# A change to a kernel

A Trainium2 kernel in raw Bass. Each change is traced through the code before it is run; then its result is given, and at the end why.

## The inputs

From the reference program:

~~~python
kernel_name = 'mk_flamingo_gated_d1_seqx_r8_426a03'
~~~

The reference program's inputs, by name, type and shape:

~~~text
x: float32 [8, 128, 128]
ctx_1024: float32 [8, 128, 128]
fside_Bx1xSxS2_0: float32 [8, 1, 128, 128]
g_xattn: float32 [1]
g_ffn: float32 [1]
L0_xattn_Wq: float32 [1024, 128]
L0_xattn_Wk: float32 [1024, 128]
L0_xattn_Wv: float32 [1024, 128]
L0_xattn_Wo: float32 [128, 1024]
L0_ffn_shared_gate: float32 [256, 128]
L0_ffn_shared_up: float32 [256, 128]
L0_ffn_shared_down: float32 [128, 256]
L0_ffn_gate_w: float32 [8, 128, 256]
L0_ffn_up_w: float32 [8, 128, 256]
L0_ffn_down_w: float32 [8, 256, 128]
L0_ffn_router_w: float32 [8, 128]
L0_ffn_routing_bias: float32 [8]
~~~

## The kernel

This version passes the check below. Parts that the changes do not touch are left out, as marked.

~~~python
from contextlib import ExitStack
from itertools import islice
import concourse.bass as bass
from concourse import mybir
ALU = mybir.AluOpType
ACT = mybir.ActivationFunctionType
F32 = mybir.dt.float32
F32R = mybir.dt.float32r
I32 = mybir.dt.int32
AX = mybir.AxisListType.X
P = 128
B = 8
HEADS = 16
DK = 64
INNER = HEADS * DK
CHUNKS = INNER // P
PAIRS = B // 2
GROUPS = 2 * B
E_ROUTED = 8
EXPERTS = E_ROUTED + 1
I_FFN = 256
EPS = 1e-5
HUGE = 3.0e38
PROJ_USES = 6
XT_USES = 2
LN2_STEPS = 10
SEED = float(0x5EF759DF - (1 << 30))
NEWTON = 3
WARM_UP = 3
def build(nc, x, ctxT, mask, wqT, wkT, wvT, woT, gu, down, routerT, rows, ident, out):
    with ExitStack() as stack:
        def sb(name, shape, dt=F32):
            return stack.enter_context(nc.sbuf_tensor(name, shape, dt))
        def bank(name):
            return stack.enter_context(nc.psum_tensor(name, [P, 512], F32))
        def sem(name):
            return stack.enter_context(nc.semaphore(name))
# ... lines 38 to 40 left out
        tanh_g = sb("tanh_g", [P, 2])
# ... lines 42 to 45 left out
        router_sb = sb("router_sb", [P, E_ROUTED])
# ... lines 47 to 49 left out
        x_sb = sb("x_sb", [P, B, P])
# ... lines 51 to 71 left out
        xn2T = sb("xn2T", [P, B * P])
        xn2T_hi, xn2T_lo = sb("xn2T_hi", [P, B * P], F32R), sb("xn2T_lo", [P, B * P], F32R)
# ... lines 74 to 76 left out
        down_sb = [sb(f"down{i}", [P, 2, P]) for i in range(2)]
        silu_sb = sb("silu_sb", [P, 2, 512])
        h_sb = sb("h_sb", [P, 2, 2, 512])
# ... lines 80 to 82 left out
        w_all = sb("w_all", [P, EXPERTS, B])
        w_col = [sb(f"w_col{i}", [P, B]) for i in range(2)]
        s_bank = [bank("s_even"), bank("s_odd")]
        pt_bank = [bank("pt0"), bank("pt1")]
        proj_bank = {"q": bank("proj_q"), "k": bank("proj_k")}
        o_bank = bank("o_bank")
        misc = bank("misc")
        g_bank, u_bank = [s_bank[0], pt_bank[0]], [s_bank[1], pt_bank[1]]
        d_bank = [proj_bank["q"], proj_bank["k"]]
        in_x0, in_x, in_ctx0, in_ctx = sem("in_x0"), sem("in_x"), sem("in_ctx0"), sem("in_ctx")
        in_w = {n: [sem(f"in_w{n}0"), sem(f"in_w{n}1")] for n in "qkv"}
        in_wo, in_ident, in_rows, in_router = sem("in_wo"), sem("in_ident"), sem("in_rows"), sem("in_router")
        in_mask = [sem("in_mask0"), sem("in_mask1")]
        in_gu = [sem("in_gu0"), sem("in_gu1")]
        in_down = [sem("in_down0"), sem("in_down1")]
        out_sem = sem("out_sem")
        tanh_ready = sem("tanh_ready")
        whi_ready = {n: sem(f"w{n}hi_ready") for n in "qkv"}
        wlo_ready = {n: [sem(f"w{n}lo_ready{i}") for i in range(2)] for n in "qkv"}
# ... lines 102 to 105 left out
        xn2_ready = sem("xn2_ready")
        xthi_ready = sem("xthi_ready")
        cvhi_ready, cvlo_ready = sem("cvhi_ready"), sem("cvlo_ready")
        misc_done, misc_free = sem("misc_done"), sem("misc_free")
        warm_ready = sem("warm_ready")
        q_done, q_free = sem("q_done"), sem("q_free")
        k_done, k_free = sem("k_done"), sem("k_free")
        s_done, ttr_done = sem("s_done"), sem("ttr_done")
        exp_done, rinv_ready, norm_done = sem("exp_done"), sem("rinv_ready"), sem("norm_done")
        t_done = sem("t_done")
        pt0_free, pt1_free = sem("pt0_free"), sem("pt1_free")
        o_done, ot_ready = sem("o_done"), sem("ot_ready")
        xn2t_ready, xn2hi_ready = sem("xn2t_ready"), sem("xn2hi_ready")
        carrier_ready = sem("carrier_ready")
        guhi_ready, gulo_ready = sem("guhi_ready"), sem("gulo_ready")
        gu_done, silu_done, h_done = sem("gu_done"), sem("silu_done"), sem("h_done")
        d_done, acc_done = sem("d_done"), sem("acc_done")
        wcol_ready = sem("wcol_ready")
        r_done, z_ready, ez_ready = sem("r_done"), sem("z_ready"), sem("ez_ready")
        route_step, shared_ready = sem("route_step"), sem("shared_ready")
        block = stack.enter_context(nc.Block())
        @block.sync
        def _(sp):
            def load_w(name, src, half):
                cols = slice(half * 512, (half + 1) * 512)
                sp.dma_start(w_raw[name][:, cols], src[:, cols]).then_inc(in_w[name][half], 16)
            load_w("k", wkT, 0)
            sp.dma_start(ctx_sb[:, 0:2 * P], ctxT[:, 0:2 * P]).then_inc(in_ctx0, 16)
            sp.dma_start(x_sb[:, 0:2, :], x[:, 0:2, :]).then_inc(in_x0, 16)
            load_w("k", wkT, 1)
            load_w("q", wqT, 0)
            load_w("q", wqT, 1)
            sp.dma_start(x_sb[:, 2:B, :], x[:, 2:B, :]).then_inc(in_x, 16)
            sp.dma_start(mask_sb[0][:], mask[0]).then_inc(in_mask[0], 16)
            load_w("v", wvT, 0)
            load_w("v", wvT, 1)
            sp.dma_start(ctx_sb[:, 2 * P:], ctxT[:, 2 * P:]).then_inc(in_ctx, 16)
            sp.dma_start(mask_sb[1][:], mask[1]).then_inc(in_mask[1], 16)
            sp.dma_start(wo_sb[:], woT).then_inc(in_wo, 16)
            sp.dma_start(router_sb[:], routerT).then_inc(in_router, 16)
            for e in range(2):
                sp.dma_start(gu_raw[e][:], gu[e]).then_inc(in_gu[e], 16)
                sp.dma_start(down_sb[e][:], down[e]).then_inc(in_down[e], 16)
            with sp.Fori(1, PAIRS) as p:
                for i in range(2):
                    sp.wait_ge(ttr_done, HEADS * (2 * p + i - 1))
                    sp.dma_start(mask_sb[i][:], mask[bass.ds(2 * p + i, 1)].rearrange("o q k -> (o q) k")).then_inc(in_mask[i], 16)
            def load_expert(e, i):
                sp.wait_ge(gulo_ready, e - 1)
                sp.dma_start(gu_raw[i][:], gu[bass.ds(e, 1)].rearrange("o h i -> (o h) i")).then_inc(in_gu[i], 16)
                sp.wait_ge(d_done, 2 * (e - 1))
                sp.dma_start(down_sb[i][:], down[bass.ds(e, 1)].rearrange("o i c h -> (o i) c h")).then_inc(in_down[i], 16)
            with sp.Fori(1, EXPERTS // 2) as q:
                load_expert(2 * q, 0)
                load_expert(2 * q + 1, 1)
            load_expert(EXPERTS - 1, 0)
            for half in range(2):
                sp.wait_ge(acc_done, 2 * (EXPERTS - 1) + half + 1)
                tiles = slice(half * B // 2, (half + 1) * B // 2)
                sp.dma_start(out[:, tiles, :], x_sb[:, tiles, :]).then_inc(out_sem, 16)
            sp.wait_ge(out_sem, 32)
        @block.tensor
        def _(pe):
            def three_pass(dst, a_hi, a_lo, b_hi, b_lo):
                pe.matmul(dst, a_hi, b_hi, start=True, stop=False)
                pe.matmul(dst, a_lo, b_hi, start=False, stop=False)
                return pe.matmul(dst, a_hi, b_lo, start=False, stop=True)
            def xn_transposes(batches, bank):
                for i, b in enumerate(batches):
                    mm = pe.transpose(bank[:, i * P:(i + 1) * P], xn[:, b, :], ident_sb[:])
                mm.then_inc(misc_done, 1)
            def project_unit(name, cols, u, at, done):
                hi, lo = (xT_hi, xT_lo) if name == "q" else (ck_hi, ck_lo)
                for c in (2 * u, 2 * u + 1):
                    w = slice(c * P, (c + 1) * P)
                    mm = three_pass(at[:, (c % 2) * 2 * P:(c % 2 + 1) * 2 * P], w_hi[name][:, w], w_lo[name][:, w],
                                    hi[:, cols], lo[:, cols])
                mm.then_inc(done, 1)
            def project(pair, u, name):
                free, done = (q_free, q_done) if name == "q" else (k_free, k_done)
                pe.wait_ge(free, PROJ_USES * pair + u)
                project_unit(name, bass.ds(pair * 2 * P, 2 * P), u, proj_bank[name], done)
            def project_v(pair, i):
                tok = slice(i * P, (i + 1) * P)
                pe.wait_ge(cvlo_ready, pair + 1)
                for half, (name, free, done) in enumerate((("q", q_free, q_done), ("k", k_free, k_done))):
                    pe.wait_ge(free, PROJ_USES * pair + 4 + i)
                    cols = slice(half * 512, (half + 1) * 512)
                    three_pass(proj_bank[name][:], cv_hi[:, tok], cv_lo[:, tok], w_hi["v"][:, cols],
                               w_lo["v"][:, cols]).then_inc(done, 1)
            def scores(g, pair, r, units=None):
                i, half = r // 2, r % 2
                q_units, k_units = units or (2 * half + 2, 2 * half + 2)
                pe.wait_ge(q_free, PROJ_USES * pair + q_units)
                pe.wait_ge(k_free, PROJ_USES * pair + k_units)
                if not (isinstance(g, int) and g == 0):
                    pe.wait_ge(ttr_done, 8 * g)
                for j in range(4):
                    for odd in range(2):
                        rows = slice(DK * odd, DK * (odd + 1))
                        mm = pe.matmul(s_bank[odd][:, j * P:(j + 1) * P], qT[rows, 4 * half + j, i * P:(i + 1) * P],
                                       kT[rows, 4 * half + j, i * P:(i + 1) * P], start=True, stop=True)
                mm.then_inc(s_done, 1)
            def transposes(g, r):
                for u, free in enumerate((pt0_free, pt1_free)):
                    pe.wait_ge(norm_done, 2 * g + u + 1)
                    if not (isinstance(g, int) and g == 0):
                        pe.wait_ge(free, g)
                    for j in range(4):
                        mm = pe.transpose(pt_bank[u][:, j * P:(j + 1) * P], probs[:, r, 4 * u + j, :], ident_sb[:])
                    mm.then_inc(t_done, 1)
            def values(g, pair, r):
                i, half = r // 2, r % 2
                pe.wait_ge(q_free, PROJ_USES * pair + 5 + i)
                pe.wait_ge(k_free, PROJ_USES * pair + 5 + i)
                pe.wait_ge(pt0_free, g + 1)
                pe.wait_ge(pt1_free, g + 1)
                if not (isinstance(g, int) and g == 0):
                    pe.wait_ge(ot_ready, g)
                for j in range(4):
                    for odd in range(2):
                        h = 8 * half + 2 * j + odd
                        mm = pe.matmul(o_bank[DK * odd:DK * (odd + 1), j * P:(j + 1) * P],
                                       v_sb[i][:, h * DK:(h + 1) * DK], probsT[:, half, 2 * j + odd, :],
                                       start=True, stop=True)
                mm.then_inc(o_done, 1)
            def out_project(b, use):
                pe.wait_ge(ot_ready, 2 * b + 2)
                pe.wait_ge(misc_free, use)
                for c in range(CHUNKS):
                    mm = pe.matmul(misc[:, 0:P], oT[:, c // 4, c % 4, :], wo_sb[:, c, :],
                                   start=(c == 0), stop=(c == CHUNKS - 1))
                mm.then_inc(misc_done, 1)
            def xn2_transposes(batches, use):
                pe.wait_ge(xn2_ready, batches[-1] + 1)
                pe.wait_ge(misc_free, use)
                xn_transposes(batches, misc)
            pe.wait_ge(warm_ready, 1)
            for _ in range(WARM_UP):
                pe.matmul(misc[:], warm[:, 0:P], warm[:], start=True, stop=True)
            first = slice(0, 2 * P)
            pe.wait_ge(cklo_ready, 1)
            pe.wait_ge(wlo_ready["k"][0], 1)
            project_unit("k", first, 0, proj_bank["k"], k_done)
            project_unit("k", first, 1, proj_bank["q"], q_done)
            pe.wait_ge(in_ident, 16)
            pe.wait_ge(xn_ready, 2)
            xn_transposes(range(2), misc)
            pe.wait_ge(wlo_ready["k"][1], 1)
            pe.wait_ge(k_free, 1)
            project_unit("k", first, 2, proj_bank["k"], k_done)
            pe.wait_ge(wlo_ready["q"][0], 1)
            pe.wait_ge(misc_free, 1)
            pe.wait_ge(q_free, 1)
            project_unit("q", first, 0, proj_bank["q"], q_done)
            pe.wait_ge(k_free, 2)
            project_unit("q", first, 1, proj_bank["k"], k_done)
            pe.wait_ge(q_free, 2)
            project_unit("k", first, 3, proj_bank["q"], q_done)
            pe.wait_ge(wlo_ready["q"][1], 1)
            pe.wait_ge(k_free, 3)
            project_unit("q", first, 2, proj_bank["k"], k_done)
            scores(0, 0, 0, units=(2, 3))
# ... lines 269 to 307 left out
                out_project(2 * p + 1, use + 1)
                scores(g + 6, p + 1, 2)
                project_v(p + 1, 1)
                values(g + 4, p + 1, 0)
            def gate_up(n, i, half, c):
                tok = slice(half * 512, (half + 1) * 512)
                for dst, at in ((g_bank[c], c * P), (u_bank[c], I_FFN + c * P)):
                    mm = three_pass(dst[:], gu_hi[i][:, at:at + P], gu_lo[i][:, at:at + P], xn2T_hi[:, tok], xn2T_lo[:, tok])
                mm.then_inc(gu_done, 1)
            def down_step(j, i, half):
                pe.wait_ge(h_done, 2 * j + 2)
                for t in range(4):
                    for c in range(2):
                        mm = pe.matmul(d_bank[half][:, t * P:(t + 1) * P], h_sb[:, half, c, t * P:(t + 1) * P],
                                       down_sb[i][:, c, :], start=(c == 0), stop=(c == 1))
                mm.then_inc(d_done, 1)
            last = PAIRS - 1
            use = XT_USES + B - 1
            transposes(13, 1)
            scores(15, last, 3)
            values(13, last, 1)
            xn2_transposes(range(4), use)
            transposes(14, 2)
            out_project(B - 2, use + 1)
            values(14, last, 2)
            transposes(15, 3)
            xn2_transposes(range(4, B - 1), use + 2)
            values(15, last, 3)
            pe.wait_ge(gulo_ready, 1)
            pe.wait_ge(ttr_done, 8 * GROUPS)
            gate_up(0, 0, 0, 0)
            out_project(B - 1, use + 3)
            gate_up(1, 0, 0, 1)
            pe.wait_ge(in_down[0], 16)
            down_step(0, 0, 0)
            xn2_transposes(range(B - 1, B), use + 4)
            pe.wait_ge(h_done, 1)
            pe.wait_ge(misc_free, use + 5)
            pe.wait_ge(in_router, 16)
            for t in range(B):
                mm = pe.matmul(misc[:, t * E_ROUTED:(t + 1) * E_ROUTED], xn2T[:, t * P:(t + 1) * P], router_sb[:],
                               start=True, stop=True)
            mm.then_inc(r_done, 1)
            gate_up(2, 0, 1, 0)
            pe.wait_ge(h_done, 2)
            gate_up(3, 0, 1, 1)
            with pe.Fori(0, E_ROUTED // 2) as q:
                for s in range(4):
                    j = 4 * q + 2 + s
                    i = (s // 2 + 1) % 2
                    if s % 2 == 0:
                        pe.wait_ge(gulo_ready, 2 * q + 2 + s // 2)
                    for c in range(2):
                        pe.wait_ge(h_done, 2 * j + c - 1)
                        gate_up(2 * j + c, i, s % 2, c)
                    if s % 2 == 1:
                        pe.wait_ge(in_down[i], 16 * (q + 1 if i else q + 2))
                    pe.wait_ge(acc_done, j - 1)
                    down_step(j - 1, i if s % 2 else 1 - i, 1 - s % 2)
            pe.wait_ge(acc_done, 2 * EXPERTS - 2)
            down_step(2 * EXPERTS - 1, 0, 1)
        @block.scalar
        def _(act):
            act.wait_ge(warm_ready, 1)
            act.activation(act_scratch[:], warm[:, 0:1], ACT.Exp)
            def split_hi(name, half):
                act.wait_ge(in_w[name][half], 16)
                cols = slice(half * 512, (half + 1) * 512)
                act.copy(w_hi[name][:, cols], w_raw[name][:, cols]).then_inc(whi_ready[name], 1)
            def xT_hi_part(n, batches, bank):
                act.wait_ge(misc_done, n)
                act.copy(xT_hi[:, batches[0] * P:(batches[-1] + 1) * P], bank[:, 0:len(batches) * P]).then_inc(xthi_ready, 1)
            def copy_q(pair, u):
                act.wait_ge(q_done, PROJ_USES * pair + u + 1)
                act.copy(qT[:, 2 * u:2 * u + 2, :].rearrange("p c t -> p (c t)"), proj_bank["q"][:]).then_inc(q_free, 1)
            def copy_v(pair, i):
                act.wait_ge(q_done, PROJ_USES * pair + 5 + i)
                act.copy(v_sb[i][:, 0:512], proj_bank["q"][:]).then_inc(q_free, 1)
            def exps(g, r, u):
                for l in range(4 * u, 4 * u + 4):
                    act.wait_ge(ttr_done, 8 * g + l + 1)
                    e = act.activation(probs[:, r, l, :], probs[:, r, l, :], ACT.Exp, bias=negmax[:, r, l:l + 1],
                                       scale=-1.0, accum_out=rowsum[:, r, l:l + 1])
                e.then_inc(exp_done, 1)
            def copy_pt(g, r):
                act.wait_ge(t_done, 2 * g + 1)
                act.copy(probsT[:, r % 2, 0:4, :].rearrange("p h q -> p (h q)"), pt_bank[0][:]).then_inc(pt0_free, 1)
            def copy_xn2T(batches, use):
                act.wait_ge(misc_done, use + 1)
                cols, n = slice(batches[0] * P, (batches[-1] + 1) * P), len(batches) * P
                act.copy(xn2T_hi[:, cols], misc[:, 0:n]).then_inc(xn2hi_ready, 1)
                act.copy(xn2T[:, cols], misc[:, 0:n]).then_inc(xn2t_ready, 1)
            split_hi("k", 0)
            act.wait_ge(in_ctx0, 16)
            act.copy(ck_hi[:, 0:2 * P], ctx_sb[:, 0:2 * P]).then_inc(ckhi_ready, 1)
            split_hi("k", 1)
            split_hi("q", 0)
            split_hi("q", 1)
            def copy_first(dst, u, n):
                act.wait_ge(q_done, n)
                act.copy(dst[:, 2 * u:2 * u + 2, :].rearrange("p c t -> p (c t)"), proj_bank["q"][:]).then_inc(q_free, 1)
            copy_first(kT, 1, 1)
            xT_hi_part(1, range(2), misc)
# ... lines 411 to 413 left out
            copy_first(kT, 3, 3)
            act.wait_ge(in_rows, 16)
            act.activation(tanh_g[:], gates, ACT.Tanh).then_inc(tanh_ready, 1)
            copy_first(qT, 3, 4)
            exps(0, 0, 0)
# ... lines 419 to 445 left out
                copy_pt(g + 4, 0)
                exps(g + 6, 2, 0)
                copy_v(p + 1, 1)
                exps(g + 6, 2, 1)
            def silu(n, c):
                act.wait_ge(gu_done, n + 1)
                act.activation(silu_sb[:, c, :], g_bank[c][:], ACT.Silu).then_inc(silu_done, 1)
            use = XT_USES + B - 1
            copy_pt(13, 1)
            exps(15, 3, 0)
            exps(15, 3, 1)
            copy_xn2T(range(4), use)
            copy_pt(14, 2)
            copy_pt(15, 3)
            copy_xn2T(range(4, B - 1), use + 2)
            silu(0, 0)
            silu(1, 1)
            copy_xn2T(range(B - 1, B), use + 4)
            silu(2, 0)
            silu(3, 1)
            act.wait_ge(z_ready, 1)
            act.activation(ez[:], z[:], ACT.Exp, scale=-1.0).then_inc(ez_ready, 1)
            with act.Fori(0, E_ROUTED // 2) as q:
                for s in range(4):
                    for c in range(2):
                        silu(8 * q + 4 + 2 * s + c, c)
        @block.vector
        def _(dve):
            def carry_wait(column):
                dve.memset(carrier[:, column:column + 1], 0.0)
            def norm1_steps(tiles, n):
                a, b = tiles[0], tiles[-1] + 1
                var, sq, y = half_var[:, a:b], square[:, a:b], rstd[:, a:b]
                for t in tiles:
                    dve.bn_stats(stats[:, t, :], x_sb[:, t, :]).then_inc(ln1_step, 1)
                    yield
                n += b - a
# ... lines 483 to 487 left out
                dve.wait_ge(ln1_step, n)
                dve.tensor_scalar(var, moments[:, a:b, 1], EPS, -0.5, ALU.add, ALU.mult).then_inc(ln1_step, 1)
                yield
                dve.wait_ge(ln1_step, n + 1)
                dve.tensor_scalar(y.bitcast(I32), var.bitcast(I32), -0.5, SEED, ALU.mult, ALU.add).then_inc(ln1_step, 1)
                yield
                n += 2
# ... lines 495 to 510 left out
            def split_lo(name, half):
                dve.wait_ge(whi_ready[name], half + 1)
                cols = slice(half * 512, (half + 1) * 512)
                dve.tensor_tensor(w_lo[name][:, cols], w_raw[name][:, cols], w_hi[name][:, cols].bitcast(F32),
                                  ALU.subtract).then_inc(wlo_ready[name][half], 1)
            def xT_lo_part(n, batches, bank):
                dve.wait_ge(xthi_ready, n)
                cols = slice(batches[0] * P, (batches[-1] + 1) * P)
                dve.tensor_tensor(xT_lo[:, cols], bank[:, 0:len(batches) * P], xT_hi[:, cols].bitcast(F32),
                                  ALU.subtract).then_inc(misc_free, 1)
            def copy_k(pair, u):
                dve.wait_ge(k_done, PROJ_USES * pair + u + 1)
                dve.tensor_copy(kT[:, 2 * u:2 * u + 2, :].rearrange("p c t -> p (c t)"), proj_bank["k"][:]).then_inc(k_free, 1)
            def copy_v(pair, i):
                dve.wait_ge(k_done, PROJ_USES * pair + 5 + i)
                dve.tensor_copy(v_sb[i][:, 512:], proj_bank["k"][:]).then_inc(k_free, 1)
            def mask_max(g, b2, r, between=iter(())):
                dve.wait_ge(s_done, g + 1)
                dve.wait_ge(in_mask[r // 2], 16 * (b2 + 1))
                carry_wait(0)
                for l in range(8):
                    dve.tensor_tensor_reduce(probs[:, r, l, :], s_bank[l % 2][:, (l // 2) * P:(l // 2 + 1) * P],
                                             mask_sb[r // 2][:], -1.0, HUGE, ALU.add, ALU.min,
                                             negmax[:, r, l:l + 1]).then_inc(ttr_done, 1)
                    next(between, None)
            def recips(g, r, quads=(0, 1)):
                for u in quads:
                    dve.wait_ge(exp_done, 2 * g + u + 1)
                    dve.reciprocal(rinv[:, r, 4 * u:4 * u + 4], rowsum[:, r, 4 * u:4 * u + 4]).then_inc(rinv_ready, 1)
            def copy_pt(g, r):
                dve.wait_ge(t_done, 2 * g + 2)
                dve.tensor_copy(probsT[:, r % 2, 4:8, :].rearrange("p h q -> p (h q)"), pt_bank[1][:]).then_inc(pt1_free, 1)
            def copy_o(g, r):
                dve.wait_ge(o_done, g + 1)
                dve.tensor_copy(oT[:, r % 2, :, :].rearrange("p c q -> p (c q)"), o_bank[:]).then_inc(ot_ready, 1)
            def x_of(b):
                return x_sb[:, bass.ds(b, 1), :].rearrange("p o d -> p (o d)")
            def add_attention(b, use):
                dve.wait_ge(misc_done, use + 1)
                dve.scalar_tensor_tensor(x_of(b), misc[:, 0:P], tanh_g[:, 0:1], x_of(b), ALU.mult, ALU.add).then_inc(misc_free, 1)
            def norm2_steps(b, use):
                n = LN2_STEPS * b
                dve.wait_ge(misc_free, use + 1)
                carry_wait(1)
                dve.bn_stats(stats2[:], x_of(b)).then_inc(ln2_step, 1)
                yield
                dve.wait_ge(ln2_step, n + 1)
                carry_wait(1)
                dve.bn_aggr(moments2[:], stats2[:]).then_inc(ln2_step, 1)
                yield
                dve.wait_ge(ln2_step, n + 2)
                dve.tensor_scalar(half_var2[:], moments2[:, 1:2], EPS, -0.5, ALU.add, ALU.mult).then_inc(ln2_step, 1)
                yield
                dve.wait_ge(ln2_step, n + 3)
                dve.tensor_scalar(rstd2[:].bitcast(I32), half_var2[:].bitcast(I32), -0.5, SEED, ALU.mult,
                                  ALU.add).then_inc(ln2_step, 1)
                yield
                for k in range(NEWTON):
                    dve.wait_ge(ln2_step, n + 4 + 2 * k)
                    dve.tensor_scalar(square2[:], rstd2[:], rstd2[:], half_var2[:], ALU.mult, ALU.mult).then_inc(ln2_step, 1)
                    yield
                    dve.wait_ge(ln2_step, n + 5 + 2 * k)
                    dve.scalar_tensor_tensor(rstd2[:], square2[:], 1.5, rstd2[:], ALU.add, ALU.mult).then_inc(ln2_step, 1)
                    yield
                dve.wait_ge(ln2_step, n + LN2_STEPS)
                xn_b = xn[:, bass.ds(b, 1), :].rearrange("p o d -> p (o d)")
                dve.tensor_scalar(xn_b, x_of(b), moments2[:, 0:1], rstd2[:], ALU.subtract, ALU.mult).then_inc(xn2_ready, 1)
                yield
            def run(steps, count):
                for _ in range(count):
                    next(steps, None)
            def finish(steps):
                for _ in steps:
                    pass
            def xn2T_lo_part(n, batches):
                dve.wait_ge(xn2hi_ready, n)
                dve.wait_ge(xn2t_ready, n)
                cols = slice(batches[0] * P, (batches[-1] + 1) * P)
                dve.tensor_tensor(xn2T_lo[:, cols], misc[:, 0:len(batches) * P], xn2T_hi[:, cols].bitcast(F32),
                                  ALU.subtract).then_inc(misc_free, 1)
            def copy_first(dst, u, n):
                dve.wait_ge(k_done, n)
                dve.tensor_copy(dst[:, 2 * u:2 * u + 2, :].rearrange("p c t -> p (c t)"), proj_bank["k"][:]).then_inc(k_free, 1)
            dve.memset(warm[:], 0.0).then_inc(warm_ready, 1)
            split_lo("k", 0)
            dve.wait_ge(ckhi_ready, 1)
            dve.tensor_tensor(ck_lo[:, 0:2 * P], ctx_sb[:, 0:2 * P], ck_hi[:, 0:2 * P].bitcast(F32),
                              ALU.subtract).then_inc(cklo_ready, 1)
# ... lines 599 to 627 left out
            with dve.Fori(0, PAIRS - 1) as p:
# ... lines 629 to 661 left out
                finish(steps)
            def hidden(n, half, c):
                dve.wait_ge(silu_done, n + 1)
                dve.tensor_tensor(h_sb[:, half, c, :], silu_sb[:, c, :], u_bank[c][:], ALU.mult).then_inc(h_done, 1)
            def column(e, i):
                dve.tensor_copy(w_col[i][:], w_all[:, bass.ds(e, 1), :].rearrange("p o t -> p (o t)")).then_inc(wcol_ready, 1)
            def add_expert(j, e, i, half):
                dve.wait_ge(d_done, j + 1)
                dve.wait_ge(wcol_ready, e + 1)
                if not (isinstance(j, int) and j < 2):
                    dve.wait_ge(acc_done, j - 1)
                for t in range(4):
                    tile = 4 * half + t
                    a = dve.scalar_tensor_tensor(x_sb[:, tile, :], d_bank[half][:, t * P:(t + 1) * P],
                                                 w_col[i][:, tile:tile + 1], x_sb[:, tile, :], ALU.mult, ALU.add)
                a.then_inc(acc_done, 1)
            use = XT_USES + B - 1
            copy_pt(13, 1)
            mask_max(15, PAIRS - 1, 3)
            copy_o(13, 1)
            recips(15, 3)
            xn2T_lo_part(1, range(4))
            copy_pt(14, 2)
            add_attention(B - 2, use + 1)
            steps = norm2_steps(B - 2, use + 1)
            run(steps, 2)
            copy_o(14, 2)
            run(steps, 4)
            finish(steps)
            copy_pt(15, 3)
            copy_o(15, 3)
            xn2T_lo_part(2, range(4, B - 1))
            dve.tensor_copy(w_all[:, 0, :], tanh_g[:, 1:2].to_broadcast([P, B])).then_inc(shared_ready, 1)
            dve.wait_ge(shared_ready, 1)
            column(0, 0)
            hidden(0, 0, 0)
            add_attention(B - 1, use + 3)
            steps = norm2_steps(B - 1, use + 3)
            run(steps, 8)
            hidden(1, 0, 1)
            finish(steps)
            xn2T_lo_part(3, range(B - 1, B))
            add_expert(0, 0, 0, 0)
            dve.wait_ge(in_rows, 16)
            dve.wait_ge(r_done, 1)
            dve.tensor_tensor(z[:], misc[:, 0:B * E_ROUTED].rearrange("p (t e) -> p t e", t=B),
                              bias_sb.unsqueeze(1).to_broadcast([P, B, E_ROUTED]), ALU.add).then_inc(z_ready, 1)
            hidden(2, 1, 0)
            hidden(3, 1, 1)
            def tiles(a):
                return a[:].unsqueeze(2).to_broadcast([P, B, E_ROUTED])
            def routing_steps():
                done = [0]
                def chained(instruction):
                    done[0] += 1
                    instruction.then_inc(route_step, 1)
                    return done[0]
                def first_of(values, top, hot):
                    yield chained(dve.tensor_reduce(top[:], values[:], AX, ALU.max))
                    yield chained(dve.tensor_tensor(cand[:], values[:], tiles(top), ALU.is_equal))
                    yield chained(dve.tensor_tensor(cand[:], cand[:], iota_sb.unsqueeze(1).to_broadcast([P, B, E_ROUTED]), ALU.mult))
                    yield chained(dve.tensor_reduce(first[:], cand[:], AX, ALU.min))
                    yield chained(dve.tensor_tensor(hot[:], cand[:], tiles(first), ALU.is_equal))
                yield chained(dve.tensor_scalar(den[:], ez[:], 1.0, None, ALU.add))
                yield chained(dve.reciprocal(prob[:], den[:]))
                yield from first_of(prob, top1, hot1)
                yield chained(dve.scalar_tensor_tensor(prob2[:], hot1[:], -2.0, prob[:], ALU.mult, ALU.add))
                yield from first_of(prob2, top2, hot2)
                yield chained(dve.tensor_tensor(total[:], top1[:], top2[:], ALU.add))
                yield chained(dve.reciprocal(total[:], total[:]))
                yield chained(dve.tensor_scalar(total[:], total[:], tanh_g[:, 1:2], None, ALU.mult))
                yield chained(dve.tensor_tensor(hot1[:], hot1[:], tiles(top1), ALU.mult))
                yield chained(dve.tensor_tensor(hot2[:], hot2[:], tiles(top2), ALU.mult))
                yield chained(dve.tensor_tensor(hot1[:], hot1[:], hot2[:], ALU.add))
                yield chained(dve.tensor_tensor(w_all[:, 1:, :].rearrange("p e t -> p t e"), hot1[:], tiles(total), ALU.mult))
            ROUTING_STEPS = 20
            def run_routing(steps, count):
                for _ in range(count):
                    n = next(steps, None)
                    if n is not None:
                        dve.wait_ge(route_step, n)
            def two_experts(q, routing=iter(())):
                for s in range(4):
                    j = 4 * q + 2 + s
                    for c in range(2):
                        hidden(2 * j + c, s % 2, c)
                        run_routing(routing, ROUTING_STEPS // 3)
                    i = (s // 2 + 1) % 2
                    e = 2 * q + 1 + s // 2
                    if s % 2:
                        run_routing(routing, ROUTING_STEPS)
                        dve.wait_ge(route_step, ROUTING_STEPS)
                        column(e, i)
                        add_expert(j - 1, e, i, 0)
                    else:
                        add_expert(j - 1, e - 1, 1 - i, 1)
            routing = routing_steps()
            dve.wait_ge(ez_ready, 1)
            run_routing(routing, ROUTING_STEPS // 3)
            two_experts(0, routing)
            with dve.Fori(1, E_ROUTED // 2) as q:
                two_experts(q)
            add_expert(2 * EXPERTS - 1, E_ROUTED, 0, 1)
        @block.gpsimd
        def _(pool):
            pool.memset(carrier[:, 2:3], 0.0).then_inc(carrier_ready, 1)
            pool.wait_ge(carrier_ready, 1)
            def carry_wait():
                pool.tensor_tensor(carrier[:, 3:4], carrier[:, 2:3], carrier[:, 2:3], ALU.add)
            def split_ctx(pair):
                cols = bass.ds(pair * 2 * P, 2 * P)
                pool.tensor_copy(cv_hi[:], ctx_sb[:, cols]).then_inc(cvhi_ready, 1)
                pool.wait_ge(cvhi_ready, pair + 1)
                carry_wait()
                pool.tensor_tensor(cv_lo[:], ctx_sb[:, cols], cv_hi[:].bitcast(F32), ALU.subtract).then_inc(cvlo_ready, 1)
            def split_lo(name, half):
                pool.wait_ge(whi_ready[name], half + 1)
                cols = slice(half * 512, (half + 1) * 512)
                pool.tensor_tensor(w_lo[name][:, cols], w_raw[name][:, cols], w_hi[name][:, cols].bitcast(F32),
                                   ALU.subtract).then_inc(wlo_ready[name][half], 1)
            def normalise(g, r):
                for u in range(2):
                    quad = probs[:, r, 4 * u:4 * u + 4, :]
                    pool.wait_ge(rinv_ready, 2 * g + u + 1)
                    pool.tensor_tensor(quad, quad, rinv[:, r, 4 * u:4 * u + 4].unsqueeze(2).to_broadcast([P, 4, P]),
                                       ALU.mult).then_inc(norm_done, 1)
            def split_expert(e, i, n):
                pool.wait_ge(in_gu[i], 16 * n)
                carry_wait()
                pool.tensor_copy(gu_hi[i][:], gu_raw[i][:]).then_inc(guhi_ready, 1)
                pool.wait_ge(guhi_ready, e + 1)
                pool.tensor_tensor(gu_lo[i][:], gu_raw[i][:], gu_hi[i][:].bitcast(F32), ALU.subtract).then_inc(gulo_ready, 1)
            pool.dma_start(ident_sb[:], ident).then_inc(in_ident, 16)
            pool.dma_start(rows_sb[:], rows.partition_broadcast(P)).then_inc(in_rows, 16)
            split_lo("k", 1)
            split_lo("q", 1)
            pool.wait_ge(in_ctx0, 16)
            split_ctx(0)
            split_lo("v", 0)
            split_lo("v", 1)
            pool.wait_ge(in_ctx, 16)
            pool.tensor_copy(ck_hi[:, 2 * P:], ctx_sb[:, 2 * P:]).then_inc(ckhi_rest, 1)
            pool.wait_ge(ckhi_rest, 1)
            pool.tensor_tensor(ck_lo[:, 2 * P:], ctx_sb[:, 2 * P:], ck_hi[:, 2 * P:].bitcast(F32),
                               ALU.subtract).then_inc(cklo_rest, 1)
            for g in range(3):
                normalise(g, g)
            with pool.Fori(0, PAIRS - 1) as p:
                normalise(4 * p + 3, 3)
                pool.wait_ge(k_done, PROJ_USES * (p + 1))
                carry_wait()
                split_ctx(p + 1)
                for r in range(3):
                    normalise(4 * p + 4 + r, r)
            split_expert(0, 0, 1)
            normalise(GROUPS - 1, 3)
            split_expert(1, 1, 1)
            def next_expert(e, i, n):
                pool.wait_ge(gu_done, 4 * (e - 1))
                split_expert(e, i, n)
            with pool.Fori(1, EXPERTS // 2) as q:
                next_expert(2 * q, 0, q + 1)
                next_expert(2 * q + 1, 1, q + 1)
            next_expert(EXPERTS - 1, 0, EXPERTS // 2 + 1)
def kernel(x, ctx_1024, fside_Bx1xSxS2_0, g_xattn, g_ffn, L0_xattn_Wq, L0_xattn_Wk, L0_xattn_Wv, L0_xattn_Wo,
           L0_ffn_shared_gate, L0_ffn_shared_up, L0_ffn_shared_down, L0_ffn_gate_w, L0_ffn_up_w, L0_ffn_down_w,
# ... lines 828 to 852 left out
    args = {n: nc.dram_tensor(n, v.shape, mybir.dt.from_np(v.dtype), kind="ExternalInput").ap() for n, v in arrays.items()}
    args["out"] = nc.dram_tensor("out", (P, B, P), F32, kind="ExternalOutput").ap()
# ... lines 855 to 858 left out
~~~

## The check

Each version is built for the chip and then run in the instruction-level simulator with its race detector on. The run must end, and the outputs must be finite and agree with the reference within bounds. A version can fail by a data race, a semaphore race, a deadlock, NaN or inf, wrong values, a read of memory that it has not written, or a refusal by the build. The simulator fills memory that was never written with NaN and refuses most reads of bytes that still belong to an earlier tile.

## Change 1, to the kernel above

~~~diff
--- before.py
+++ after.py
@@ -18,6 +18,7 @@
 GROUPS = 2 * B
 E_ROUTED = 8
 EXPERTS = E_ROUTED + 1
+STEPS = 2 * EXPERTS
 I_FFN = 256
 EPS = 1e-5
 HUGE = 3.0e38
@@ -120,6 +121,7 @@
         guhi_ready, gulo_ready = sem("guhi_ready"), sem("gulo_ready")
         gu_done, silu_done, h_done = sem("gu_done"), sem("silu_done"), sem("h_done")
         d_done, acc_done = sem("d_done"), sem("acc_done")
+        d_last, acc_last = sem("d_last"), sem("acc_last")
         wcol_ready = sem("wcol_ready")
         r_done, z_ready, ez_ready = sem("r_done"), sem("z_ready"), sem("ez_ready")
         route_step, shared_ready = sem("route_step"), sem("shared_ready")
@@ -159,11 +161,12 @@
                 load_expert(2 * q, 0)
                 load_expert(2 * q + 1, 1)
             load_expert(EXPERTS - 1, 0)
-            for half in range(2):
-                sp.wait_ge(acc_done, 2 * (EXPERTS - 1) + half + 1)
-                tiles = slice(half * B // 2, (half + 1) * B // 2)
+            sp.wait_ge(acc_done, STEPS - 1)
+            sp.dma_start(out[:, 0:B // 2, :], x_sb[:, 0:B // 2, :]).then_inc(out_sem, 16)
+            for n, tiles in ((2, slice(B // 2, B // 2 + 2)), (4, slice(B // 2 + 2, B))):
+                sp.wait_ge(acc_last, n)
                 sp.dma_start(out[:, tiles, :], x_sb[:, tiles, :]).then_inc(out_sem, 16)
-            sp.wait_ge(out_sem, 32)
+            sp.wait_ge(out_sem, 48)
         @block.tensor
         def _(pe):
             def three_pass(dst, a_hi, a_lo, b_hi, b_lo):
@@ -236,10 +239,6 @@
                     mm = pe.matmul(misc[:, 0:P], oT[:, c // 4, c % 4, :], wo_sb[:, c, :],
                                    start=(c == 0), stop=(c == CHUNKS - 1))
                 mm.then_inc(misc_done, 1)
-            def xn2_transposes(batches, use):
-                pe.wait_ge(xn2_ready, batches[-1] + 1)
-                pe.wait_ge(misc_free, use)
-                xn_transposes(batches, misc)
             pe.wait_ge(warm_ready, 1)
             for _ in range(WARM_UP):
                 pe.matmul(misc[:], warm[:, 0:P], warm[:], start=True, stop=True)
@@ -314,44 +313,58 @@
                 for dst, at in ((g_bank[c], c * P), (u_bank[c], I_FFN + c * P)):
                     mm = three_pass(dst[:], gu_hi[i][:, at:at + P], gu_lo[i][:, at:at + P], xn2T_hi[:, tok], xn2T_lo[:, tok])
                 mm.then_inc(gu_done, 1)
-            def down_step(j, i, half):
+            def down_step(j, i, half, last=False):
                 pe.wait_ge(h_done, 2 * j + 2)
                 for t in range(4):
                     for c in range(2):
                         mm = pe.matmul(d_bank[half][:, t * P:(t + 1) * P], h_sb[:, half, c, t * P:(t + 1) * P],
                                        down_sb[i][:, c, :], start=(c == 0), stop=(c == 1))
-                mm.then_inc(d_done, 1)
+                    if last:
+                        mm.then_inc(d_last, 1)
+                if not last:
+                    mm.then_inc(d_done, 1)
             last = PAIRS - 1
             use = XT_USES + B - 1
+            def router(tiles):
+                for t in tiles:
+                    mm = pe.matmul(o_bank[:, t * E_ROUTED:(t + 1) * E_ROUTED], xn2T[:, t * P:(t + 1) * P], router_sb[:],
+                                   start=True, stop=True)
+                return mm
             transposes(13, 1)
+            pe.wait_ge(xn2_ready, 4)
+            pe.wait_ge(misc_free, use)
+            xn_transposes(range(4), misc)
             scores(15, last, 3)
             values(13, last, 1)
-            xn2_transposes(range(4), use)
             transposes(14, 2)
             out_project(B - 2, use + 1)
             values(14, last, 2)
             transposes(15, 3)
-            xn2_transposes(range(4, B - 1), use + 2)
-            values(15, last, 3)
             pe.wait_ge(gulo_ready, 1)
             pe.wait_ge(ttr_done, 8 * GROUPS)
             gate_up(0, 0, 0, 0)
-            out_project(B - 1, use + 3)
+            values(15, last, 3)
+            pe.wait_ge(xn2_ready, 6)
+            pe.wait_ge(k_free, PROJ_USES * PAIRS)
+            xn_transposes(range(4, 6), proj_bank["k"])
+            out_project(B - 1, use + 2)
+            pe.wait_ge(in_router, 16)
             gate_up(1, 0, 0, 1)
+            pe.wait_ge(xn2t_ready, 2)
+            router(range(6))
             pe.wait_ge(in_down[0], 16)
             down_step(0, 0, 0)
-            xn2_transposes(range(B - 1, B), use + 4)
+            pe.wait_ge(xn2_ready, B)
+            pe.wait_ge(misc_free, use + 4)
+            xn_transposes(range(6, B), misc)
             pe.wait_ge(h_done, 1)
             pe.wait_ge(misc_free, use + 5)
-            pe.wait_ge(in_router, 16)
-            for t in range(B):
-                mm = pe.matmul(misc[:, t * E_ROUTED:(t + 1) * E_ROUTED], xn2T[:, t * P:(t + 1) * P], router_sb[:],
-                               start=True, stop=True)
-            mm.then_inc(r_done, 1)
             gate_up(2, 0, 1, 0)
+            pe.wait_ge(xn2t_ready, 3)
+            router(range(6, B)).then_inc(r_done, 1)
             pe.wait_ge(h_done, 2)
             gate_up(3, 0, 1, 1)
-            with pe.Fori(0, E_ROUTED // 2) as q:
+            def two_experts(q):
                 for s in range(4):
                     j = 4 * q + 2 + s
                     i = (s // 2 + 1) % 2
@@ -362,10 +375,14 @@
                         gate_up(2 * j + c, i, s % 2, c)
                     if s % 2 == 1:
                         pe.wait_ge(in_down[i], 16 * (q + 1 if i else q + 2))
-                    pe.wait_ge(acc_done, j - 1)
+                    if not (isinstance(q, int) and j < 3):
+                        pe.wait_ge(acc_done, j - 2)
                     down_step(j - 1, i if s % 2 else 1 - i, 1 - s % 2)
-            pe.wait_ge(acc_done, 2 * EXPERTS - 2)
-            down_step(2 * EXPERTS - 1, 0, 1)
+            two_experts(0)
+            with pe.Fori(1, E_ROUTED // 2) as q:
+                two_experts(q)
+            pe.wait_ge(acc_done, STEPS - 2)
+            down_step(STEPS - 1, 0, 1, last=True)
         @block.scalar
         def _(act):
             act.wait_ge(warm_ready, 1)
@@ -392,11 +409,11 @@
             def copy_pt(g, r):
                 act.wait_ge(t_done, 2 * g + 1)
                 act.copy(probsT[:, r % 2, 0:4, :].rearrange("p h q -> p (h q)"), pt_bank[0][:]).then_inc(pt0_free, 1)
-            def copy_xn2T(batches, use):
-                act.wait_ge(misc_done, use + 1)
-                cols, n = slice(batches[0] * P, (batches[-1] + 1) * P), len(batches) * P
-                act.copy(xn2T_hi[:, cols], misc[:, 0:n]).then_inc(xn2hi_ready, 1)
-                act.copy(xn2T[:, cols], misc[:, 0:n]).then_inc(xn2t_ready, 1)
+            def copy_xn2T(batches, n, bank):
+                act.wait_ge(misc_done, n)
+                cols, width = slice(batches[0] * P, (batches[-1] + 1) * P), len(batches) * P
+                act.copy(xn2T_hi[:, cols], bank[:, 0:width]).then_inc(xn2hi_ready, 1)
+                act.copy(xn2T[:, cols], bank[:, 0:width]).then_inc(xn2t_ready, 1)
             split_hi("k", 0)
             act.wait_ge(in_ctx0, 16)
             act.copy(ck_hi[:, 0:2 * P], ctx_sb[:, 0:2 * P]).then_inc(ckhi_ready, 1)
@@ -452,15 +469,15 @@
                 act.activation(silu_sb[:, c, :], g_bank[c][:], ACT.Silu).then_inc(silu_done, 1)
             use = XT_USES + B - 1
             copy_pt(13, 1)
+            copy_xn2T(range(4), use + 1, misc)
             exps(15, 3, 0)
             exps(15, 3, 1)
-            copy_xn2T(range(4), use)
             copy_pt(14, 2)
             copy_pt(15, 3)
-            copy_xn2T(range(4, B - 1), use + 2)
             silu(0, 0)
+            copy_xn2T(range(4, 6), use + 3, proj_bank["k"])
             silu(1, 1)
-            copy_xn2T(range(B - 1, B), use + 4)
+            copy_xn2T(range(6, B), use + 5, misc)
             silu(2, 0)
             silu(3, 1)
             act.wait_ge(z_ready, 1)
@@ -582,11 +599,11 @@
             def finish(steps):
                 for _ in steps:
                     pass
-            def xn2T_lo_part(n, batches):
+            def xn2T_lo_part(n, batches, bank):
                 dve.wait_ge(xn2hi_ready, n)
                 dve.wait_ge(xn2t_ready, n)
                 cols = slice(batches[0] * P, (batches[-1] + 1) * P)
-                dve.tensor_tensor(xn2T_lo[:, cols], misc[:, 0:len(batches) * P], xn2T_hi[:, cols].bitcast(F32),
+                dve.tensor_tensor(xn2T_lo[:, cols], bank[:, 0:len(batches) * P], xn2T_hi[:, cols].bitcast(F32),
                                   ALU.subtract).then_inc(misc_free, 1)
             def copy_first(dst, u, n):
                 dve.wait_ge(k_done, n)
@@ -678,33 +695,33 @@
             use = XT_USES + B - 1
             copy_pt(13, 1)
             mask_max(15, PAIRS - 1, 3)
+            xn2T_lo_part(1, range(4), misc)
             copy_o(13, 1)
             recips(15, 3)
-            xn2T_lo_part(1, range(4))
             copy_pt(14, 2)
             add_attention(B - 2, use + 1)
             steps = norm2_steps(B - 2, use + 1)
             run(steps, 2)
             copy_o(14, 2)
-            run(steps, 4)
+            run(steps, 3)
+            copy_pt(15, 3)
             finish(steps)
-            copy_pt(15, 3)
+            dve.tensor_copy(w_all[:, 0, :], tanh_g[:, 1:2].to_broadcast([P, B])).then_inc(shared_ready, 1)
             copy_o(15, 3)
-            xn2T_lo_part(2, range(4, B - 1))
-            dve.tensor_copy(w_all[:, 0, :], tanh_g[:, 1:2].to_broadcast([P, B])).then_inc(shared_ready, 1)
+            hidden(0, 0, 0)
             dve.wait_ge(shared_ready, 1)
             column(0, 0)
-            hidden(0, 0, 0)
+            xn2T_lo_part(2, range(4, 6), proj_bank["k"])
             add_attention(B - 1, use + 3)
             steps = norm2_steps(B - 1, use + 3)
             run(steps, 8)
             hidden(1, 0, 1)
             finish(steps)
-            xn2T_lo_part(3, range(B - 1, B))
             add_expert(0, 0, 0, 0)
+            xn2T_lo_part(3, range(6, B), misc)
             dve.wait_ge(in_rows, 16)
             dve.wait_ge(r_done, 1)
-            dve.tensor_tensor(z[:], misc[:, 0:B * E_ROUTED].rearrange("p (t e) -> p t e", t=B),
+            dve.tensor_tensor(z[:], o_bank[:, 0:B * E_ROUTED].rearrange("p (t e) -> p t e", t=B),
                               bias_sb.unsqueeze(1).to_broadcast([P, B, E_ROUTED]), ALU.add).then_inc(z_ready, 1)
             hidden(2, 1, 0)
             hidden(3, 1, 1)
@@ -740,28 +757,47 @@
                     n = next(steps, None)
                     if n is not None:
                         dve.wait_ge(route_step, n)
-            def two_experts(q, routing=iter(())):
+            def two_experts(q):
                 for s in range(4):
                     j = 4 * q + 2 + s
+                    i = (s // 2 + 1) % 2
                     for c in range(2):
                         hidden(2 * j + c, s % 2, c)
-                        run_routing(routing, ROUTING_STEPS // 3)
-                    i = (s // 2 + 1) % 2
                     e = 2 * q + 1 + s // 2
                     if s % 2:
-                        run_routing(routing, ROUTING_STEPS)
-                        dve.wait_ge(route_step, ROUTING_STEPS)
                         column(e, i)
                         add_expert(j - 1, e, i, 0)
                     else:
                         add_expert(j - 1, e - 1, 1 - i, 1)
             routing = routing_steps()
             dve.wait_ge(ez_ready, 1)
-            run_routing(routing, ROUTING_STEPS // 3)
-            two_experts(0, routing)
+            run_routing(routing, 5)
+            hidden(4, 0, 0)
+            run_routing(routing, 2)
+            hidden(5, 0, 1)
+            run_routing(routing, 5)
+            hidden(6, 1, 0)
+            run_routing(routing, 2)
+            hidden(7, 1, 1)
+            run_routing(routing, ROUTING_STEPS)
+            add_expert(1, 0, 0, 1)
+            column(1, 1)
+            add_expert(2, 1, 1, 0)
+            hidden(8, 0, 0)
+            hidden(9, 0, 1)
+            add_expert(3, 1, 1, 1)
+            hidden(10, 1, 0)
+            hidden(11, 1, 1)
+            column(2, 0)
+            add_expert(4, 2, 0, 0)
             with dve.Fori(1, E_ROUTED // 2) as q:
                 two_experts(q)
-            add_expert(2 * EXPERTS - 1, E_ROUTED, 0, 1)
+            dve.wait_ge(acc_done, STEPS - 2)
+            for t in range(B // 2):
+                tile = B // 2 + t
+                dve.wait_ge(d_last, t + 1)
+                dve.scalar_tensor_tensor(x_sb[:, tile, :], d_bank[1][:, t * P:(t + 1) * P], w_col[0][:, tile:tile + 1],
+                                         x_sb[:, tile, :], ALU.mult, ALU.add).then_inc(acc_last, 1)
         @block.gpsimd
         def _(pool):
             pool.memset(carrier[:, 2:3], 0.0).then_inc(carrier_ready, 1)
@@ -804,8 +840,10 @@
             pool.wait_ge(ckhi_rest, 1)
             pool.tensor_tensor(ck_lo[:, 2 * P:], ctx_sb[:, 2 * P:], ck_hi[:, 2 * P:].bitcast(F32),
                                ALU.subtract).then_inc(cklo_rest, 1)
+            split_expert(0, 0, 1)
             for g in range(3):
                 normalise(g, g)
+            split_expert(1, 1, 1)
             with pool.Fori(0, PAIRS - 1) as p:
                 normalise(4 * p + 3, 3)
                 pool.wait_ge(k_done, PROJ_USES * (p + 1))
@@ -813,9 +851,7 @@
                 split_ctx(p + 1)
                 for r in range(3):
                     normalise(4 * p + 4 + r, r)
-            split_expert(0, 0, 1)
             normalise(GROUPS - 1, 3)
-            split_expert(1, 1, 1)
             def next_expert(e, i, n):
                 pool.wait_ge(gu_done, 4 * (e - 1))
                 split_expert(e, i, n)
~~~

### Trace

1. Hunks in order.
- `STEPS = 18`; new semaphores `d_last`, `acc_last`.
- SP: three output DMAs, waiting on `acc_done >= 17`, `acc_last >= 2` and `acc_last >= 4`; `out_sem` target 48.
- PE: `xn2_transposes` is inlined.
- PE: `down_step(last=True)` increments `d_last` per tile. The router writes `o_bank`, batches 4-5 transpose into `proj_bank["k"]`, and the tail is reordered.
- PE: `two_experts(0)` is unrolled; the `acc_done` wait becomes `j - 2`.
- ACT: `copy_xn2T` takes a count and a bank; reordered.
- DVE: `xn2T_lo_part` takes a bank; `z` reads `o_bank`.
- DVE: q=0 is written out; the final accumulation runs per tile on `d_bank[1]`.
- Pool: `split_expert(0)` and `split_expert(1)` move earlier.

2. Counts on `misc_done` and `misc_free`, with `use = 9`. The passing code waits `misc_free >= 9` before transposes 0-3 and `misc_done >= 10` after them.
- New `misc_done` order: transposes 0-3 give 10, `out_project(6)` 11, transposes 4-5 12, `out_project(7)` 13, transposes 6-7 14.
- ACT waits 10, 12, 14. `add_attention(6, 10)` waits 11 and `add_attention(7, 12)` waits 13. These match.
- New `misc_free` order: lo part 1 gives 10, add 6 gives 11, lo part 2 gives 12, add 7 gives 13, lo part 3 gives 14.
- `out_project(6, 10)` needs 10. `out_project(7, 11)` needs 11, the last reader of `misc`. Transposes 6-7 need 13 and `gate_up(2)` needs 14. `norm2_steps` needs 11 and 13. Every wait names the right producer.
- Increments 1 to 9 of `misc_free` come from lines left out.

3. Does the reordered tail form a cycle?
- Transposes 0-3 now precede `scores(15)`. Counts 1-9 are two xT uses plus one prior increment and the attention adds. DVE's loop ends before `copy_pt(13, 1)`, so none of them can follow `mask_max(15)`. Whether one needs `scores(15)` is decided by loop bodies left out.
- ACT copy 1 needs only `misc_done` 10. DVE lo part 1 follows `mask_max(15)`, and `out_project(6)` comes after `scores(15)`.
- `gate_up(0)` writes `s_bank[0]` and `s_bank[1]` after `ttr_done >= 128`. It reads `xn2T_lo[0:512]`, covered by the earlier wait `misc_free >= 10`.
- `values(15)` needs `copy_pt(15)` on both engines; these need only `t_done` 31 and 32.
- `gate_up(1)` writes both `pt_bank`s, freed by the `pt0_free`/`pt1_free >= 16` waits in `values(15)`.
- `down_step(0)` needs `h_done >= 2`. `hidden(1)` follows `add_attention(7)` (13, issued earlier by PE) and `silu(1)`. Transposes 6-7 need `finish(steps)`. No cycle appears.

4. Bank reuse in the tail.
- `proj_bank["k"]`: transposes wait `k_free >= 24`. ACT reads it, then DVE reads after `xn2t_ready >= 2`, so the two readers are serial. It is next written as `d_bank[1]` by `down_step(1)`, after PE waited `misc_free >= 14`.
- `o_bank`: `router(range(6))` follows `out_project(7)`'s wait `ot_ready >= 16`, which is `copy_o(15)`. It reads `xn2T[0:768]` after `xn2t_ready >= 2`.
- `router(range(6, B))` writes columns 48-63 with no reader active, and `z` waits `r_done`. Matmuls complete in program order, per the Trainium skill, TensorE: Matmul & The Clock Gate, so one increment covers all eight.
- `d_bank[0]` at `down_step(0)`: its last reader, ACT `copy_v`, is covered by the `q_free >= 24` wait in `values(15)` (18+5+1).

5. The relaxed `acc_done >= j - 2`. `down_step(j-1)` overwrites the bank last written by step j-3, read by `add_expert(j-3)`, which raises `acc_done` to j-2.
- j=2: step 1 has no earlier expert in `d_bank[1]`; skipping is sound by step 4.
- j=3: step 2 waits 1, `add_expert(0)`.
- j=10: step 9 waits 8, `add_expert(7)`.
- j=17: step 16 waits 15. Step 17 waits 16, `add_expert(15)`.
Each is exact.

6. Unrolled q=0 on DVE. PE order: `gate_up` 4, 5, down 1, `gate_up` 6, 7, down 2, 8, 9, down 3.
- `gate_up(6)` waits `h_done >= 5`, `gate_up(7)` waits 6, down 2 waits `h_done >= 6` and `acc_done >= 1`. DVE issues `hidden(4..7)` before `add_expert(1)`, and nothing there needs `acc_done >= 2`. Down 3 needs 2, after `hidden(7)`.
- `hidden(4)` overwrites `h_sb[:, 0, 0]`, read by down 0; DVE waited `d_done >= 1` in `add_expert(0)`.
- Does `hidden(6, 1, 0)` overwrite `h_sb[:, 1, 0]` while down 1 reads it? `add_expert(1)` no longer precedes it. The chain is `gate_up(6)` completing after down 1 in matmul order, then `gu_done`, `silu(6)`, `silu_done >= 7`. That orders it.
- Routing: 5+2+5+2+6 = 20 steps, each followed by its `route_step` wait, so `w_all` is complete before `column(1, 1)`.
- `column(2, 0)` rewrites `w_col[0]`, last read by `add_expert(1)`; `add_expert(3)` waited `acc_done >= 2` in between.

7. Pool and SP. `split_expert(0, 0, 1)` waits on `in_gu[0]`, whose DMA SP issues before its first wait. `gu_hi`/`gu_lo` allocations lie in lines left out. `gulo_ready` counts keep their order. SP's first output DMA waits 17, `add_expert(16)`, the last writer of tiles 0-3. The waits `acc_last` 2 and 4 cover tiles 4-5 and 6-7, and 3×16 = 48. `w_col[0]` holds expert 8 from `column(8, 0)`.

8. The final step. `d_bank[1]` is `proj_k`, `[P, 512]` fp32, 2048 bytes a partition, exactly one bank.
- PE, t=0: two matmuls into `d_bank[1][:, 0:128]`, then `mm.then_inc(d_last, 1)`. t=1 follows with no wait and writes `[:, 128:256]`; t=2 and t=3 likewise.
- DVE, t=0: `dve.wait_ge(d_last, 1)`, then it reads `d_bank[1][:, 0:128]` on all 128 partitions.
- Is that read ordered against PE's writes for t=1, 2, 3? PE waits only `acc_done >= 16` and `h_done >= 36`, both before t=0, and never waits on `acc_last`. DVE has waited only for `d_last >= 1`.
- The bytes are disjoint, but bank and quadrants are the same. The Trainium skill, PSUM — Partial Sum Buffer, states that a TensorE write and a VectorE read on one bank × quadrant collide even at disjoint columns, and that guarding must be by bank.
- The passing code read the bank only after `d_done`, once all eight matmuls had ended. Now the reads for t=0, 1, 2 are unordered against later matmuls; only t=3 is safe.

9. Weighing. Steps 2 to 7 found matching counts, no cycle and no unordered access in the printed lines. Step 8 found a missing ordering that exists on every schedule: the VectorE read of `d_bank[1]` after `d_last >= 1` against TensorE's remaining writes to the same bank. It is the only fault found, and the check counts a PSUM bank conflict as a data race. The forecast is a data race in the last down step.

Verdict before the run: it fails with a data race (chance of passing: 14 in 100).

### Result

The version failed with a data race.

~~~text
PsumBankConflict: PSUM bank conflict (core 0): DVE READ(proj_k) and the earlier PE WRITE(proj_k) both use PSUM bank 5, partitions 0-31, and nothing orders them: the earlier instruction is PE instruction #1075 and engine DVE is only synchronized with PE instructions through #1069.
Prior Instruction I-1087 :  PE Matmult out=[dt.float32@proj_k_set+384:[[512, 128], [1, 128]]] in=[dt.float32@down0_set+128:[[256, 128], [1, 128]], dt.float32@h_sb_set+1920:[[2048, 128], [1, 128]]] start_tensor_calc=False stop_tensor_calc=True tile_size=(128, 128) tile_position=(0, 0)  update:S[d_last]++1
Current Instruction I-2208 : DVE TensorScalarPtr wait:S[d_last]>=1 out=[dt.float32@x_sb_set+512:[[1024, 128], [1, 128]]] in=[dt.float32@proj_k_set:[[512, 128], [1, 128]], dt.float32@w_col0_set+4:[[8, 128], [1, 1]], dt.float32@x_sb_set+512:[[1024, 128], [1, 128]]] op0=AluOpType.mult reverse0=False op1=AluOpType.add reverse1=False apply_transpose=False is_tensor_scalar_addr=False is_scalar_tensor_tensor=True is_tensor_tensor_scan=False negate_second_output=False  update:S[acc_last]++1
~~~

## Trying a fix

Step 8 already found this fault. I-1087 is the `t=3` matmul into `proj_k_set+384`; I-2208 is the `t=0` read released by `S[d_last]>=1`; both use bank 5. Each tile needs its own bank; `h_done >= 36` frees all four in `g_bank` and `u_bank`.

~~~diff
--- before.py
+++ after.py
@@ -317,6 +317,7 @@
                 pe.wait_ge(h_done, 2 * j + 2)
                 for t in range(4):
+                    dst = (g_bank + u_bank)[t] if last else d_bank[half]
                     for c in range(2):
-                        mm = pe.matmul(d_bank[half][:, t * P:(t + 1) * P], h_sb[:, half, c, t * P:(t + 1) * P],
+                        mm = pe.matmul(dst[:, t * P:(t + 1) * P], h_sb[:, half, c, t * P:(t + 1) * P],
                                        down_sb[i][:, c, :], start=(c == 0), stop=(c == 1))
                     if last:
@@ -797,5 +798,5 @@
                 tile = B // 2 + t
                 dve.wait_ge(d_last, t + 1)
-                dve.scalar_tensor_tensor(x_sb[:, tile, :], d_bank[1][:, t * P:(t + 1) * P], w_col[0][:, tile:tile + 1],
+                dve.scalar_tensor_tensor(x_sb[:, tile, :], (g_bank + u_bank)[t][:, t * P:(t + 1) * P], w_col[0][:, tile:tile + 1],
                                          x_sb[:, tile, :], ALU.mult, ALU.add).then_inc(acc_last, 1)
         @block.gpsimd
~~~

After `d_last >= t + 1`, both matmuls of tile t have ended and later ones write other banks, so no read shares a bank with a pending write. The new risk is reuse: `hidden(35)` is counted in `h_done >= 36` and follows every `silu`, so both reading engines have finished with the four banks. No count or allocation changes. A fault hidden behind the first could only lie in the last adds or output DMAs, whose waits match. Chance of passing: 93 in 100.

The patched version passed the check.

The pass confirms the cure in the simulator; it was not run on a chip. The per-tile overlap and all three output DMAs stay. PE's `acc_done >= STEPS - 2` wait now guards no bank, since the last step leaves `d_bank[1]` alone. "Each tile needs its own bank" is too strong: one bank with a wait for `d_last >= 4` is ordered too. "could only lie in" is too narrow: wrong values also show only at the end.

## Why change 1 failed

The rule comes from the Trainium skill, PSUM — Partial Sum Buffer: a TensorE write and a VectorE read in one bank × quadrant collide even at disjoint columns. Before the change, `add_expert` waited on `d_done`, incremented once after all eight matmuls. On a chip (not run) the same page gives `PSUM_COLLISION`, status 1004 and wrong reads when the accesses overlap.

The trace in hindsight. Step 8 decided it. Step 3's "two xT uses plus one prior increment" was a guess; steps 2 and 3 rested on left-out loop bodies. The patched version ran to its end, which settles the deadlock doubt.

To carry over. When a change splits one completion increment into per-tile increments so that a reader starts early, check whether the tiles share a PSUM bank. A VectorE or ScalarE read must be ordered against every TensorE write into that bank × quadrant, even at disjoint columns.
